# A change to a kernel

A Trainium2 kernel in raw Bass. Each change is traced through the code before it is run; then its result is given, and at the end why.

## The inputs

From the reference program:

~~~python
kernel_name = 'mk_gnn_preln_d2_gnn_r8_1c6ff8'
~~~

The reference program's inputs, by name, type and shape:

~~~text
x: float32 [1250, 512]
src: int32 [41250]
dst: int32 [41250]
edge_attr_128: float32 [41250, 128]
edge_attr_20: float32 [41250, 20]
edge_attr_4: float32 [41250, 4]
edge_weight: float32 [41250]
L0_gnn_W1: float32 [512, 640]
L0_gnn_b1: float32 [512]
L0_gnn_W2: float32 [512, 512]
L0_gnn_b2: float32 [512]
L0_gnn_W_ih: float32 [1536, 512]
L0_gnn_W_hh: float32 [1536, 512]
L0_gnn_b_ih: float32 [1536]
L0_gnn_b_hh: float32 [1536]
L0_gnn_gamma: float32 [512]
L0_gnn_beta: float32 [512]
L0_gnn_run_mean: float32 [512]
L0_gnn_run_var: float32 [512]
L1_gnn_w_in2f_s: float32 [128, 32]
L1_gnn_w_in2f_v: float32 [128, 32]
L1_gnn_W1: float32 [20, 32]
L1_gnn_b1: float32 [32]
L1_gnn_W2: float32 [32, 192]
L1_gnn_b2: float32 [192]
L1_gnn_w_f2o1_s: float32 [64, 128]
L1_gnn_w_f2o1_v: float32 [64, 128]
L1_gnn_w_f2o2_s: float32 [128, 128]
L1_gnn_w_f2o2_v: float32 [128, 128]
~~~

## The kernel

This version passes the check below. Parts that the changes do not touch are left out, as marked.

~~~python
import concourse.bass as bass
from concourse import mybir
from contextlib import ExitStack
P = 128
N, HD, ED = 1250, 512, 128
KC = HD // P
F, R = 32, 20
NE = 41250
GT = 4
GE = GT * P
NG = -(-NE // GE)
NT = NG * GT
CU = 4
# ... lines 14 to 19 left out
NC = 250
NCH = N // NC
NTL = 125
NTT = N // NTL
CB = 9
ROW = 136
# ... lines 26 to 31 left out
GP = 656
GATES = (CI - 1) * GP
assert GATES >= 2 * KC * 3 * HD and NG == CI * CU + 1 and NG % MU == 0 and NG == 2 * CI + 1 + 2 * NCH * KC and NG == CB * (2 * NCH - 1)
def need(engine, semaphore, value):
# ... lines 36 to 42 stand in the diff
        def sb(name, shape, dt=f32):
            return ctx.enter_context(nc.sbuf_tensor(name, shape, dt))
        def sem(name):
            return ctx.enter_context(nc.semaphore(name))
        xT = sb("xT", [P, KC, N])
# ... lines 48 to 54 stand in the diff
        whh = big[:, KC * 3 * HD:2 * KC * 3 * HD].rearrange("p (k n) -> p k n", k=KC)
        b_ih = sb("b_ih", [P, 3 * KC])
        b_hh = sb("b_hh", [P, 3 * KC])
        b_rz = sb("b_rz", [P, 2 * KC])
        bn = sb("bn", [P, 4, KC])
        bn_scale = sb("bn_scale", [P, KC])
# ... lines 61 to 68 left out
        src0 = sb("src0", [P, NT], i32)
        dst0 = sb("dst0", [P, NT], i32)
        dstm = sb("dstm", [P, NT], i32)
        src_f = sb("src_f", [P, NT])
        rel = sb("rel", [P, NT])
        fine = sb("fine", [P, NT])
        coarse = sb("coarse", [P, NT])
        y4 = sb("y4", [P, NT, 4])
        base_i = sb("base_i", [P, NG], i32)
        base_f = sb("base_f", [P, NG])
        base2_f = sb("base2_f", [P, NG])
        base2_i = sb("base2_i", [P, NG], i32)
        first_key = sb("first_key", [1, NG, 2])
# ... lines 82 to 88 stand in the diff
        zero = sb("zero", [P, 1])
        lane = sb("lane", [P, 1], i32)
        lane_f = sb("lane_f", [P, 1])
        slot_f = sb("slot_f", [P, 1])
        rank_f = sb("rank_f", [P, 1])
        digit_i = sb("digit_i", [P, 4, 1], i32)
# ... lines 95 to 97 left out
        offsets = sb("offsets", [P, COARSE, NG])
        oh_fine = sb("oh_fine", [P, 2, GT, FINE], bf16)
        oh_coarse = sb("oh_coarse", [P, 2, GT, COARSE], bf16)
        fine_T = sb("fine_T", [P, 2, P])
        spread = sb("spread", [P, 2, GT, COARSE])
        lows = sb("lows", [P, 2, GT, COARSE])
# ... lines 104 to 113 stand in the diff
        hid = aux[HID:HID + F + 1, 0:2 * GE]
        hid_ones = aux[HID + F:HID + F + 1, 0:2 * GE]
        scratch = sb("scratch", [P, N])
        hid_abs = scratch[HID:HID + F, 0:2 * GE]
        frow_t = sb("frow_t", [P, 2, GT, ROW])
        oh = sb("oh", [P, 2, GT, W])
        oh_sum = sb("oh_sum", [P, 2, W])
        idx = sb("idx", [P, CU, GT], i32)
# ... lines 122 to 128 stand in the diff
        def tile_slot(u, j):
            s = GT * (u % 2) + j
            return work[:, s, :] if u < 2 else second[:, s, :]
        def slots(first, count, width):
            return work[:, first:first + count, :].rearrange("p a b -> p (a b)")[:, 0:width]
        dev = big[:, 0:KC * N].rearrange("p (k n) -> p k n", k=KC)
        sq = big[:, KC * N:2 * KC * N].rearrange("p (k n) -> p k n", k=KC)
        std = big[:, 2 * KC * N:2 * KC * N + N]
# ... lines 137 to 140 left out
        counts = work[:, 4:8, :].rearrange("p a b -> p (a b)").bitcast(bf16)[:, 0:COARSE * NG].rearrange("p (c g) -> p c g", g=NG)
        setup_i = [key_row[:, 0, 0:P], key_row[:, 0, P:2 * P]]
# ... lines 143 to 156 left out
        key2, rel2, left2 = fine, coarse, src_f
        acc2 = aggT[:, 0:3, :]
        banks = [ctx.enter_context(nc.psum_tensor(f"bank{b}", [P, 512], f32)) for b in range(6)]
# ... lines 160 to 166 left out
        P_d = nc.dram_tensor("P_d", (N, HD), f32, kind="Internal").ap()
        G_d = nc.dram_tensor("G_d", (N, P), f32, kind="Internal").ap()
        rows_d = nc.dram_tensor("rows_d", (NT * P, ROW), f32, kind="Internal").ap()
        x_loaded, weights_loaded, edges_loaded, w2_loaded, big_loaded, x_again = (
            sem(k) for k in ("x_loaded", "weights_loaded", "edges_loaded", "w2_loaded", "big_loaded", "x_again"))
        keys_loaded = sem("keys_loaded")
        zeroed, prep_done, iota_done, stored = (sem(k) for k in ("zeroed", "prep_done", "iota_done", "stored"))
        bn_var, bn_std, miss_sum, miss_total, flag_set, flag2_set, agg_ready, acc2_ready = (
            sem(k) for k in ("bn_var", "bn_std", "miss_sum", "miss_total", "flag_set", "flag2_set", "agg_ready", "acc2_ready"))
        dve_link, pool_passed, pe_passed = sem("dve_link"), sem("pool_passed"), sem("pe_passed")
        ln = [{k: sem(f"ln{l}_{k}") for k in ("mean", "dev", "sq", "var", "std", "rstd", "norm", "done")} for l in range(2)]
# ... lines 178 to 184 stand in the diff
            sem("f_" + k) for k in ("ld", "h", "abs", "exp", "ln", "pos", "hid", "w", "roww", "rowy", "st"))
        gathered = [sem(f"gathered{u}") for u in range(CU)]
        ea_s = [sem("ea_s0"), sem("ea_s1")]
        c_idx, c_e, c_add, c_relu, c_oh, c_seg, c_acc = (sem("c_" + k) for k in ("idx", "e", "add", "relu", "oh", "seg", "acc"))
        l_ld, l_e, l_add, l_relu, l_oh, l_seg, l_acc, l_gat, l_idx, l_key = (
            sem("l_" + k) for k in ("ld", "e", "add", "relu", "oh", "seg", "acc", "gat", "idx", "key"))
        n_ld, n_idx, n_gat, n_prod, n_msg, n_oh, n_seg, n_acc = (
# ... lines 192 to 198 stand in the diff
            sem("m_" + k) for k in ("base", "spread", "idx", "prod", "msg", "rel", "oh", "seg", "acc"))
        o_mm1, o_ev, o_abs, o_exp, o_ln, o_pos, o_ssp, o_mm2, o_out = (
            sem("o_" + k) for k in ("mm1", "ev", "abs", "exp", "ln", "pos", "ssp", "mm2", "out"))
        WL, EL = 19, 6
        def beside_turn(i):
            return i, 2 * i, 2, 128 * i
        last_turn = (CI, NG - 1, 1, 128 * CI)
# ... lines 206 to 211 left out
        def _(sp):
            def load(dst, name, done):
                sp.dma_start(dst, a[name]).then_inc(done, 16)
            load(xT[:, :, :], "xT", x_loaded)
            load(wbuf[:, :, :], "w1h", weights_loaded)
# ... lines 217 to 223 stand in the diff
                load(bn[:, k, :], name, weights_loaded)
            load(w_in[:, 0, :], "w_in_s", weights_loaded)
# ... lines 226 to 231 stand in the diff
            load(wo2[:, 0, :], "wo2s", weights_loaded)
            load(wo2[:, 1, :], "wo2v", weights_loaded)
            def store_table(l, dram, width):
                with sp.Fori(0, NTT // 2) as i:
                    for q in range(2):
                        sp.wait_ge(tb[l]["out"], 2 * i + q + 1)
# ... lines 238 to 244 stand in the diff
                need(sp, t_rank, s)
# ... lines 246 to 271 stand in the diff
                filter_load(*beside_step(n))
            store_table(1, G_d, P)
            sp.wait_ge(f_st, 64 * NG)
            sp.dma_start(first_key[0:1, :, :], rows_d[0:NT * P:GE, P + 4:P + 6].rearrange("(o g) k -> o g k", o=1)).then_inc(m_base, 16)
            sp.wait_ge(ln[1]["done"], NCH)
            def row_load(g, u):
                need(sp, m_msg, g - MU + 1)
                need(sp, m_rel, g - MU + 1)
                sp.dma_start(rows[u], rows_d[ds(g * GE, GE), :].rearrange("(t p) r -> p t r", p=P)).then_inc(m_ld[u], 16)
            for u in range(MU):
                row_load(u, u)
            with sp.Fori(1, NG // MU) as i:
                for u in range(MU):
                    row_load(MU * i + u, u)
            sp.wait_ge(flag2_set, 1)
            missed = sp.value_load(flag2[0:1, 0:1], min_val=0, max_val=NT * P)
            with sp.If(missed != 0):
                with sp.Fori(0, NT) as t:
                    sp.wait_ge(n_acc, MCH * t + 1)
                    sp.dma_start(rows[0][:, 0, :], rows_d[ds(t * P, P), :]).then_inc(n_ld, 16)
            for c, (n0, nn) in enumerate(PIECES):
                sp.wait_ge(o_out, c + 1)
                sp.dma_start(out[:, :, n0:n0 + nn], xT[:, :, n0:n0 + nn]).then_inc(stored, 16)
# ... lines 295 to 301 stand in the diff
            nc.gpsimd.memset(aggT[:, :, :], 0.0).then_inc(agg_zeroed, 1)
            gp.wait_ge(edges_loaded, 16 * EL)
            for q in range(2):
                gp.wait_ge(tb[0][f"st{q}"], 16 * (NTT // 2))
            gp.wait_ge(s_off, 1)
            def scatter(s, f, nq, st, part):
                if part == 0:
# ... lines 309 to 311 left out
                    gp.sem_inc(pool_passed, 1)
                for j in range(GT):
                    gp.indirect_dma_start(rows_d[:, :], bass.IndirectOffsetOnAxis(ap=place[:, part, j:j + 1], axis=0),
                                          frow_t[:, part, j, :], None).then_inc(f_st, 16)
            def gather(g, u):
# ... lines 317 to 319 left out
                gp.sem_inc(pool_passed, 1)
# ... lines 321 to 336 left out
            missed = gp.value_load(flag[0:1, 0:1], min_val=0, max_val=NT * P)
            with gp.If(missed != 0):
                gp.wait_ge(c_seg, NG)
                with gp.Fori(0, NT) as t:
                    gp.wait_ge(l_acc, LCH * t + 1)
                    nc.gpsimd.tensor_copy(idx[:, 0, 0:1], src0[:, ds(t, 1)]).then_inc(l_idx, 1)
                    gp.wait_ge(l_idx, t + 1)
                    gp.sem_inc(pool_passed, 1)
# ... lines 345 to 349 left out
            for q in range(2):
                gp.wait_ge(tb[1][f"st{q}"], 16 * (NTT // 2))
            def gather2(g, u, n):
                need(gp, m_msg, g - MR + 1)
                gp.wait_ge(m_idx, g + 1)
                gp.sem_inc(pool_passed, 1)
# ... lines 356 to 364 left out
            missed = gp.value_load(flag2[0:1, 0:1], min_val=0, max_val=NT * P)
            with gp.If(missed != 0):
                with gp.Fori(0, NT) as t:
                    gp.wait_ge(n_acc, MCH * t + 1)
                    gp.wait_ge(n_ld, 16 * (t + 1))
                    gp.sem_inc(pool_passed, 1)
                    nc.gpsimd.tensor_copy(idx[:, 0, 0:1], rows[0][:, 0, P + 5:P + 6]).then_inc(n_idx, 1)
                    gp.wait_ge(n_idx, t + 1)
                    gp.sem_inc(pool_passed, 1)
# ... lines 374 to 376 left out
        def _(act):
            s = nc.scalar
            def norm_and_table(l, width, scale):
# ... lines 380 to 385 left out
                def rectify(c):
                    act.wait_ge(ln[l]["norm"], c + 1)
                    s.activation(hT[:, :, ds(c * NC, NC)], dev[:, :, ds(c * NC, NC)], ACT.Relu).then_inc(ln[l]["done"], 1)
                    act.wait_ge(ln[l]["done"], c + 1)
                    for q in range(2):
                        need(act, tb[l]["mm"], 2 * c + q - 1)
                        s.activation(stage[q][:, :, 0:NTL], hT[:, :, ds((2 * c + q) * NTL, NTL)], ACT.Copy).then_inc(tb[l]["stage"], 1)
                def tiles_out(c):
                    for q in range(2):
                        act.wait_ge(tb[l]["mm"], 2 * c + q + 1)
                        need(act, tb[l][f"st{q}"], 16 * c)
                        s.activation(tab[q][0:NTL, 0:width], banks[2 + q][0:NTL, 0:width], ACT.Copy, scale=scale).then_inc(tb[l]["out"], 1)
# ... lines 398 to 419 left out
            act.dma_start(base_i[:, :], a["base"].broadcast_to([P, NG])).then_inc(edges_loaded, 16)
            act.wait_ge(prep_done, 1)
            norm_and_table(0, HD, 1.0)
            act.wait_ge(bn_var, 1)
            s.activation(bn_scale[:, :], bn_scale[:, :], ACT.Sqrt).then_inc(bn_std, 1)
            act.wait_ge(weights_loaded, 16 * WL)
            s.preload_act_table_set("natural_log_exp_and_others")
            def fine_out(k, f, nq, st):
                act.wait_ge(t_tr, k + 1)
                need(act, t_look, k)
                s.activation(fine_T[:, 0:nq, :].rearrange("p q e -> p (q e)"), turned[:, 0:nq * P], ACT.Copy).then_inc(t_fT, 1)
            def hidden_abs(k, f, nq, st):
                h = hid_abs[:, 0:nq * GE]
                act.wait_ge(f_h, k + 1)
                need(act, f_hid, k)
                s.activation(h, pair_banks[HID:HID + F, 0:nq * GE], ACT.Abs, bias=fb1).then_inc(f_abs, 1)
            def hidden_exp(k, f, nq, st):
                h = hid_abs[:, 0:nq * GE]
                act.wait_ge(f_abs, k + 1)
                s.activation(h, h, ACT.Exp, scale=-1.0).then_inc(f_exp, 1)
            def hidden_ln(k, f, nq, st):
                h = hid_abs[:, 0:nq * GE]
                act.wait_ge(f_exp, k + 1)
                s.activation(h, h, ACT.Ln, bias=1.0).then_inc(f_ln, 1)
            def filters_out(k, f, nq, st):
                act.wait_ge(f_w, k + 1)
# ... lines 446 to 451 stand in the diff
                    s.activation(tile_slot(u, j), tile_slot(u, j), ACT.Relu).then_inc(c_relu, 1)
# ... lines 453 to 468 stand in the diff
                turn(i)
            relu(NG - 1, 0, range(GT))
            fine_out(*last_turn)
            hidden_abs(*last_turn)
            hidden_exp(*last_turn)
            hidden_ln(*last_turn)
            filters_out(*last_turn)
            act.wait_ge(flag_set, 1)
# ... lines 477 to 482 stand in the diff
                act.wait_ge(d_mm2, c + 1)
                for j in range(KC):
                    last = s.activation(agg2[:, j, :], banks[j // 2][:, 256 * (j % 2):256 * (j % 2) + NC], ACT.Copy)
# ... lines 486 to 506 left out
            def targets(g, u, n):
                act.wait_ge(m_ld[u], 16 * n)
                need(act, m_gat[u % MR], 64 * (gather_uses(u, n) - 1))
                s.activation(idx[:, u % MR, :], rows[u][:, :, P + 5], ACT.Copy).then_inc(m_idx, 1)
# ... lines 511 to 532 left out
        def _(dve):
            v = nc.vector
            chain = [0]
            def link(ins):
                chain[0] += 1
                ins.then_inc(dve_link, 1)
                dve.wait_ge(dve_link, chain[0])
# ... lines 540 to 545 left out
            v.memset(hid_ones, 1.0).then_inc(prep_done, 1)
            dve.wait_ge(iota_done, 2)
# ... lines 548 to 553 left out
            def layer_norm(l, beside):
                def less_mean(c):
                    dve.wait_ge(ln[l]["mean"], c + 1)
                    v.tensor_tensor(dev[:, :, ds(c * NC, NC)], xT[:, :, ds(c * NC, NC)], banks[0][:, 0:NC].unsqueeze(1).broadcast_to([P, KC, NC]),
                                    ALU.subtract).then_inc(ln[l]["dev"], 1)
                def scaled(c):
# ... lines 560 to 563 left out
                    v.tensor_tensor(dev[:, :, ds(c * NC, NC)], dev[:, :, ds(c * NC, NC)], r.unsqueeze(1).broadcast_to([P, KC, NC]), ALU.mult).then_inc(ln[l]["norm"], 1)
# ... lines 565 to 591 left out
            v.tensor_reduce(n_left[:, :], in_win, AX.X, ALU.add).then_inc(miss_sum, 1)
            dve.wait_ge(weights_loaded, 16 * WL)
# ... lines 594 to 596 left out
            v.tensor_scalar(bn_scale[:, :], bn[:, 3, :], BN_EPS, None, ALU.add).then_inc(bn_var, 1)
            dve.wait_ge(x_loaded, 16)
            def batch_hots(n, q):
                need(dve, s_count, n - 1)
                tiles = ds(n * CB * GT, CB * GT)
                v.tensor_tensor(hot_f[q], iota[:, 0:FINE].unsqueeze(1).broadcast_to([P, CB * GT, FINE]),
                                fine[:, tiles].unsqueeze(2).broadcast_to([P, CB * GT, FINE]), ALU.is_equal)
                v.tensor_tensor(hot_c[q], iota[:, 0:COARSE].unsqueeze(1).broadcast_to([P, CB * GT, COARSE]),
                                coarse[:, tiles].unsqueeze(2).broadcast_to([P, CB * GT, COARSE]), ALU.is_equal).then_inc(s_oh, 1)
# ... lines 606 to 608 left out
            def count_beside(c):
                batch_hots(2 * c, 0)
                if not isinstance(c, int) or c > 0:
                    count_out(2 * c - 1, 1)
                if not isinstance(c, int) or c < NCH - 1:
# ... lines 614 to 619 stand in the diff
            v.tensor_scalar(earlier[:, :], iota[:, 0:P], lane_f[:, :], None, ALU.is_lt)
            v.tensor_scalar(own_tile[:, :], iota[:, 0:GT], slot_f[:, :], None, ALU.is_equal)
# ... lines 622 to 627 stand in the diff
                v.tensor_tensor(oh_coarse[:, q:q + nq, :, :].rearrange("p q t k -> p (q t) k"), iota[:, 0:COARSE].unsqueeze(1).broadcast_to([P, nq * GT, COARSE]),
                                coarse[:, ds(g * GT, nq * GT)].unsqueeze(2).broadcast_to([P, nq * GT, COARSE]), ALU.is_equal).then_inc(done, 1)
            dve.wait_ge(s_hist, 2 * NCH - 1)
            flat_off, flat_cnt = offsets[:, :, :].rearrange("p c g -> p (c g)"), counts.rearrange("p c g -> p (c g)")
            v.tensor_reduce(total, counts, AX.X, ALU.add)
            link(v.tensor_tensor_scan(flat_off, flat_cnt, zero[:, :].broadcast_to([P, COARSE * NG]), 0.0, ALU.add, ALU.add))
            link(v.tensor_tensor(flat_off, flat_off, flat_cnt, ALU.subtract))
# ... lines 635 to 638 left out
            link(v.tensor_tensor(offsets[:, :, :], offsets[:, :, :], lead.unsqueeze(2).broadcast_to([P, COARSE, NG]), ALU.add))
            dve.wait_ge(bn_std, 1)
            link(v.reciprocal(bn_shift[:, :], bn_scale[:, :]))
            link(v.tensor_tensor(bn_scale[:, :], bn_shift[:, :], bn[:, 0, :], ALU.mult))
            link(v.tensor_tensor(bn_shift[:, :], bn_scale[:, :], bn[:, 2, :], ALU.mult))
            link(v.tensor_tensor(bn_shift[:, :], bn[:, 1, :], bn_shift[:, :], ALU.subtract))
# ... lines 645 to 647 left out
            def hots(s, f, nq, st):
                need(dve, t_tr, s)
                need(dve, t_low, 2 * s)
                one_hots(f, 0, nq, t_oh)
                need(dve, t_look, s)
# ... lines 653 to 666 stand in the diff
                                oh_coarse[:, 0:nq, :, :], ALU.mult).then_inc(t_low, 1)
                dve.wait_ge(t_low, 2 * s + 1)
                v.tensor_reduce(before[:, 0:nq, :], lows[:, 0:nq, :, :], AX.X, ALU.add).then_inc(t_low, 1)
            def hidden_max(s, f, nq, st):
                dve.wait_ge(f_abs, s + 1)
                need(dve, f_w, s)
                v.tensor_scalar(hid[0:F, 0:nq * GE], pair_banks[HID:HID + F, 0:nq * GE], fb1, 0.0, ALU.add, ALU.max).then_inc(f_pos, 1)
            def hidden_sum(s, f, nq, st):
                dve.wait_ge(f_pos, s + 1)
                dve.wait_ge(f_ln, s + 1)
                h = hid[0:F, 0:nq * GE]
                v.scalar_tensor_tensor(h, h, -LOG2, hid_abs[:, 0:nq * GE], ALU.add, ALU.add).then_inc(f_hid, 1)
            def settle(s, f, nq, st):
                need(dve, f_st, st)
                row = frow_t[:, 0:nq, :, :].rearrange("p q t r -> p (q t) r")
                v.tensor_copy(row[:, :, P:P + 4], y4[:, ds(f * GT, nq * GT), :])
                v.tensor_copy(row[:, :, P + 4], src_f[:, ds(f * GT, nq * GT)])
                v.tensor_copy(row[:, :, P + 5], dst0[:, ds(f * GT, nq * GT)]).then_inc(f_rowy, 1)
                dve.wait_ge(t_low, 2 * s + 2)
                dve.wait_ge(t_rank, s + 1)
                v.tensor_tensor(place[:, 0:nq, :], before[:, 0:nq, :], rank[:, 0:nq, :], ALU.add).then_inc(t_place, 1)
            def windows(g, u):
                need(dve, c_seg, g - 1)
                v.tensor_tensor(oh[:, u % 2, :, :], iota[:, 0:W].unsqueeze(1).broadcast_to([P, GT, W]),
# ... lines 691 to 696 stand in the diff
                        dve.wait_ge(gathered[u], 64 * n)
                    dve.wait_ge(c_e, GT * g + j + 1)
                    v.tensor_tensor(tile_slot(u, j), tile_slot(u, j), banks[j][:, :], ALU.add).then_inc(c_add, 1)
            def take_up(g, u):
                dve.wait_ge(c_seg, g + 1)
                need(dve, c_acc, 2 * g)
                if isinstance(g, int) and g == 0:
                    dve.wait_ge(agg_zeroed, 1)
                base = dve.value_load(base_i[0:1, ds(g, 1)], min_val=0, max_val=N - 1)
                v.tensor_tensor(aggT[:, :, ds(base, W)], aggT[:, :, ds(base, W)], seg[u % 2], ALU.add).then_inc(c_acc, 1)
                v.tensor_tensor(degree[:, ds(base, W)], degree[:, ds(base, W)], seg_deg[u % 2], ALU.add).then_inc(c_acc, 1)
            def block_of(g, u, n, begin, middle, end, first=False):
                windows(g, u)
# ... lines 710 to 715 stand in the diff
                end()
            def nothing():
                pass
            def turn(i):
                item = beside_turn(i)
                block_of(CU * i, 0, i + 1, lambda: hots(*item), nothing, lambda: ranks(*item, 0), isinstance(i, int))
# ... lines 722 to 727 stand in the diff
            block_of(NG - 1, 0, CI + 1, lambda: hots(*last_turn), nothing, lambda: ranks(*last_turn, 0))
            take_up(NG - 1, 0)
            own_offset(*last_turn)
            hidden_max(*last_turn)
            hidden_sum(*last_turn)
            settle(*last_turn)
            dve.wait_ge(c_acc, 2 * NG)
            missed = dve.value_load(flag[0:1, 0:1], min_val=0, max_val=NT * P)
# ... lines 736 to 742 stand in the diff
                    v.tensor_scalar(before[:, 0, 0:1], rel_t, 0.0, None, ALU.is_lt)
                    v.tensor_scalar(before[:, 0, 1:2], rel_t, float(W), None, ALU.is_ge)
                    v.tensor_scalar(before[:, 0, 2:3], dst_t, 1.0, None, ALU.add).then_inc(l_key, 1)
                    dve.wait_ge(l_key, 3 * t + 1)
                    v.tensor_tensor(before[:, 0, 3:4], before[:, 0, 0:1], before[:, 0, 1:2], ALU.add).then_inc(l_key, 1)
# ... lines 748 to 754 stand in the diff
                    for k in range(LCH):
                        dve.wait_ge(l_seg, LCH * t + k + 1)
                        for b, (n0, nn) in enumerate(PIECES):
                            if k < KC:
                                last = v.tensor_tensor(aggT[:, k, n0:n0 + nn], aggT[:, k, n0:n0 + nn], banks[1 + b][:, 0:nn], ALU.add)
                            else:
                                last = v.tensor_tensor(degree[:, n0:n0 + nn], degree[:, n0:n0 + nn], banks[1 + b][0:1, 0:nn], ALU.add)
                        last.then_inc(l_acc, 1)
                dve.wait_ge(l_acc, LCH * NT + 1)
            v.memset(zero[:, :], 0.0).then_inc(agg_ready, 1)
            dve.wait_ge(x_again, 16)
            with dve.Fori(0, NCH) as c:
                for j in range(KC):
                    q, n = j % 2, KC * c + j
                    x1, h = xT[:, j, ds(c * NC, NC)], hT[:, j, ds(c * NC, NC)]
                    r, z = gate[q]
                    cnd, dif = cand[q]
# ... lines 772 to 778 left out
                    settle(*item)
                    dve.wait_ge(d_sig, n + 1)
                    dve.wait_ge(d_n, n + 1)
                    v.scalar_tensor_tensor(cnd, banks[3 + 2 * q][:, 256:256 + NC], b_hh[:, 2 * KC + j:2 * KC + j + 1], r, ALU.add, ALU.mult).then_inc(d_hn, 1)
# ... lines 783 to 796 stand in the diff
            link(v.memset(acc2, 0.0))
            dve.wait_ge(m_spread, 1)
            link(v.tensor_scalar(base2_f[:, :], banks[7][:, 0:NG], float(N - 1), None, ALU.min))
            link(v.tensor_copy(base2_i[:, :], base2_f[:, :]))
            v.tensor_scalar(base2_f[:, :], base2_f[:, :], -1.0, None, ALU.mult).then_inc(m_start, 1)
            def messages(row, ft, m, pr, t, prod_sem, prod_n, done):
# ... lines 803 to 816 left out
                v.tensor_tensor(p3, vec, over_c(flt[3]), ALU.mult).then_inc(prod_sem, 1)
# ... lines 818 to 821 left out
                v.tensor_tensor(mb[:, :, :, 1], p3, ys.unsqueeze(3).broadcast_to([P, t, 3, F]), ALU.mult).then_inc(done, 1)
            def message_dve(g, u, n):
                dve.wait_ge(m_rel, g + 1)
                need(dve, m_seg, g - MR + 1)
                v.tensor_tensor(oh2[:, u % MR, :, :], iota[:, 0:W2].unsqueeze(1).broadcast_to([P, GT, W2]),
                                rel2[:, ds(g * GT, GT)].unsqueeze(2).broadcast_to([P, GT, W2]), ALU.is_equal).then_inc(m_oh, 1)
# ... lines 828 to 831 left out
            def take_up2(g, u):
                dve.wait_ge(m_seg, g + 1)
                need(dve, m_acc, g)
                base = dve.value_load(base2_i[0:1, ds(g, 1)], min_val=0, max_val=N - 1)
                v.tensor_tensor(acc2[:, :, ds(base, W2)], acc2[:, :, ds(base, W2)], seg2[u % MR], ALU.add).then_inc(m_acc, 1)
# ... lines 837 to 844 left out
            take_up2(NG - 2, MU - 2)
            take_up2(NG - 1, MU - 1)
            dve.wait_ge(m_acc, NG)
            v.tensor_scalar(in_win, rel2[:, :], float(W2), None, ALU.is_ge)
            link(v.tensor_scalar(left2[:, :], key2[:, :], float(N), None, ALU.is_lt))
            link(v.tensor_tensor(in_win, in_win, left2[:, :], ALU.mult))
            v.tensor_reduce(n_left[:, :], in_win, AX.X, ALU.add).then_inc(miss_sum, 1)
            link(v.tensor_scalar(left2[:, :], key2[:, :], 1.0, None, ALU.add))
            link(v.tensor_tensor(left2[:, :], left2[:, :], in_win, ALU.mult))
            link(v.tensor_scalar(left2[:, :], left2[:, :], -1.0, None, ALU.add))
            dve.wait_ge(miss_total, 2)
            v.tensor_copy(flag2[0:1, 0:1], banks[7][0:1, 0:1]).then_inc(flag2_set, 1)
# ... lines 857 to 868 stand in the diff
                        for b, (n0, nn) in enumerate(PIECES):
                            last = v.tensor_tensor(acc2[rows_k, k, n0:n0 + nn], acc2[rows_k, k, n0:n0 + nn], banks[1 + b][rows_k, 0:nn], ALU.add)
                        last.then_inc(n_acc, 1)
                dve.wait_ge(n_acc, MCH * NT + 1)
            v.memset(zero[:, :], 0.0).then_inc(acc2_ready, 1)
            for c, (n0, nn) in enumerate(PIECES):
                dve.wait_ge(o_abs, c + 1)
                need(dve, o_mm2, c)
                u = work[:, 1, 0:nn]
                v.tensor_scalar(u, banks[0][:, 0:nn], 0.125, 0.0, ALU.mult, ALU.max).then_inc(o_pos, 1)
                dve.wait_ge(o_pos, c + 1)
                dve.wait_ge(o_ln, c + 1)
                v.scalar_tensor_tensor(u, u, -LOG2, work[:, 0, 0:nn], ALU.add, ALU.add).then_inc(o_ssp, 1)
# ... lines 882 to 887 left out
        def _(pe):
            mm = nc.tensor.matmul
# ... lines 890 to 900 left out
            def table_tile(l, t, q):
                pe.wait_ge(tb[l]["stage"], t + 1)
# ... lines 903 to 910 left out
                last.then_inc(tb[l]["mm"], 1)
# ... lines 912 to 938 left out
            pe.wait_ge(prep_done, 1)
            pe.wait_ge(x_loaded, 16)
            pe.wait_ge(weights_loaded, 16 * WL)
            norm_and_table(0, lambda c, half: count(2 * c + half, half))
            pe.wait_ge(s_set, 1)
            mm(banks[7][:, 0:COARSE], others, start_c, start=True, stop=False)
            mm(banks[7][:, 0:COARSE], behind, total, start=False, stop=True).then_inc(s_corr, 1)
            pe.wait_ge(miss_sum, 1)
# ... lines 947 to 952 stand in the diff
                pe.wait_ge(t_oh, s + 1)
                need(pe, f_roww, s)
                for q in range(nq):
                    last = nc.tensor.transpose(turned[:, q * P:(q + 1) * P], oh_fine[:, q, :, :].rearrange("p t k -> p (t k)"), ident[:, :])
                last.then_inc(t_tr, 1)
            def look(s, f, nq, st):
                pe.wait_ge(t_spread, s + 1)
                pe.wait_ge(t_fT, s + 1)
                for q in range(nq):
                    last = mm(looked[:, q * GT * COARSE:(q + 1) * GT * COARSE], fine_T[:, q, :],
                              spread[:, q, :, :].rearrange("p t c -> p (t c)"), start=True, stop=True)
                last.then_inc(t_look, 1)
            def hidden_product(s, f, nq, st):
                pe.wait_ge(t_low, 2 * s + 1)
                pe.wait_ge(f_ld, 16 * s + 16)
                pe.sem_inc(pe_passed, 1)
                for q in range(nq):
                    last = mm(pair_banks[HID:HID + F, q * GE:(q + 1) * GE], fw1, feat_in[:, q * GE:(q + 1) * GE], start=True, stop=True)
                last.then_inc(f_h, 1)
            def filter_product(s, f, nq, st):
                pe.wait_ge(f_hid, s + 1)
# ... lines 974 to 984 stand in the diff
                    need(pe, c_acc, 2 * (g - 1))
                pe.wait_ge(c_relu, GT * g + j + 1)
                for k in range(KC):
                    mm(seg[u % 2][:, k, :], tile_slot(u, j)[:, k * P:(k + 1) * P], oh[:, u % 2, j, :],
                       start=(j == 0 and k == 0), stop=(j == GT - 1), skip_group_check=True)
                if j == GT - 1:
                    mm(seg_deg[u % 2], ones[:, 0:1], oh_sum[:, u % 2, :], start=False, stop=True, skip_group_check=True).then_inc(c_seg, 1)
            def block_of(g, u, n, tiles, first=False):
                for j in tiles:
                    edge_product(g, u, n, j)
                    if not first:
                        segment(g - 1, (u - 1) % CU, j)
            def turn(i):
# ... lines 998 to 1009 left out
                block_of(CU * i + 3, 3, 2 * i + 2, range(2, GT))
# ... lines 1011 to 1013 left out
            block_of(NG - 1, 0, 2 * CI + 1, range(GT))
            turn_fine(*last_turn)
            for j in range(GT):
                segment(NG - 1, 0, j)
            look(*last_turn)
            hidden_product(*last_turn)
            filter_product(*last_turn)
            pe.wait_ge(flag_set, 1)
            missed = pe.value_load(flag[0:1, 0:1], min_val=0, max_val=NT * P)
# ... lines 1023 to 1030 stand in the diff
                        if k:
                            pe.wait_ge(l_acc, LCH * t + k + 1)
                        for b, (n0, nn) in enumerate(PIECES):
                            if k < KC:
                                last = mm(banks[1 + b][:, 0:nn], work[:, 0, k * P:(k + 1) * P], ohf[:, n0:n0 + nn], start=True, stop=True)
                            else:
                                last = mm(banks[1 + b][0:1, 0:nn], ones[:, 0:1], ohf[:, n0:n0 + nn], start=True, stop=True)
                        last.then_inc(l_seg, 1)
            pe.wait_ge(agg_ready, 1)
            pe.wait_ge(w2_loaded, 32)
# ... lines 1041 to 1076 left out
            pe.wait_ge(tb[1]["out"], NTT)
            pe.wait_ge(m_base, 16)
            mm(banks[7][:, 0:NG], ones[0:1, :], first_key[0:1, :, 0], start=True, stop=True).then_inc(m_spread, 1)
# ... lines 1080 to 1095 left out
            mm(banks[7][:, 0:1], ones[:, :], n_left[:, :], start=True, stop=True).then_inc(miss_total, 1)
            pe.wait_ge(flag2_set, 1)
            missed = pe.value_load(flag2[0:1, 0:1], min_val=0, max_val=NT * P)
            with pe.If(missed != 0):
                with pe.Fori(0, NT) as t:
                    pe.wait_ge(n_msg, t + 1)
                    pe.wait_ge(n_oh, t + 1)
                    for k in range(MCH):
                        pe.wait_ge(n_acc, MCH * t + k + 1)
# ... lines 1105 to 1179 left out
~~~

## The check

Each version is built for the chip and then run in the instruction-level simulator with its race detector on. The run must end, and the outputs must be finite and agree with the reference within bounds. A version can fail by a data race, a semaphore race, a deadlock, NaN or inf, wrong values, a read of memory that it has not written, or a refusal by the build. The simulator fills memory that was never written with NaN and refuses most reads of bytes that still belong to an earlier tile. The race detector takes semaphore waits and drains, with what follows from them, as order. Queue order serves between TensorE's matmuls and transposes, except in the row-tile case below; on another engine it does not order a compute instruction's write after an earlier compute instruction's read, whatever the distance. It also counts as data races, when nothing orders them, two engines on one PSUM bank and 32-partition quadrant, reads included; two matmuls from different row tiles of one tiling mode into one bank and quadrant; and two Pool instructions in which different Q7 cores both read or both write the same 16 partitions, the cores being counted from each operand's start partition. A wait on an engine's compute instruction covers its earlier compute instructions. Most reads of SBUF or PSUM bytes last written under another tensor's name are refused, padding included.

## Change 1, to the kernel above

~~~diff
--- before.py
+++ after.py
@@ -36,7 +36,7 @@
     if not isinstance(value, int) or value > 0:
         engine.wait_ge(semaphore, value)
 def graph_kernel(nc, a, out):
-    f32, i32, bf16 = mybir.dt.float32, mybir.dt.int32, mybir.dt.bfloat16
+    f32, i32, bf16, f32r = mybir.dt.float32, mybir.dt.int32, mybir.dt.bfloat16, mybir.dt.float32r
     ALU, ACT, AX = mybir.AluOpType, mybir.ActivationFunctionType, mybir.AxisListType
     ds = bass.ds
     with ExitStack() as ctx:
@@ -48,7 +48,7 @@
         hT = sb("hT", [P, KC, N])
         aggT = sb("aggT", [P, KC, NW])
         wbuf = sb("wbuf", [P, KC, HD])
-        w1e = sb("w1e", [P, HD])
+        w1e = [sb("w1e_high", [P, HD], f32r), sb("w1e_low", [P, HD], f32r)]
         bias_row = sb("bias_row", [1, HD])
         big = sb("big", [P, GATES])
         wih = big[:, 0:KC * 3 * HD].rearrange("p (k n) -> p k n", k=KC)
@@ -82,7 +82,7 @@
         n_left = sb("n_left", [P, 1])
         flag = sb("flag", [1, 1], i32)
         flag2 = sb("flag2", [1, 1], i32)
-        iota = sb("iota", [P, N])
+        iota = sb("iota", [P, P])
         ones = sb("ones", [P, P])
         onesm = sb("onesm", [P, P])
         epsb = sb("epsb", [P, 1])
@@ -104,10 +104,11 @@
         rank = sb("rank", [P, 2, GT])
         before = sb("before", [P, 2, GT])
         place = sb("place", [P, 2, GT], i32)
-        eq = sb("eq", [P, 2, GT, P], bf16)
+        eq = sb("eq", [P, GT, P], bf16)
         key_row = sb("key_row", [P, 2, GE], i32)
         work = sb("work", [P, 8, HD])
-        ea = sb("ea", [P, 2, GE])
+        ea_high = sb("ea_high", [P, 2, GE], f32r)
+        ea_low = sb("ea_low", [P, 2, GE], f32r)
         aux = sb("aux", [P, NW])
         degree = aux[0:1, :]
         feat_in = aux[INP:INP + R, 0:2 * GE]
@@ -122,7 +123,10 @@
         in_win, tmp_e, srck = scratch[:, 0:NT], scratch[:, NT:2 * NT], scratch[:, 2 * NT:3 * NT].bitcast(i32)
         spare = offsets[:, :, :].rearrange("p c g -> p (c g)")
         dst_f, rcut = spare[:, 0:NT], spare[:, NT:2 * NT]
-        scratch_i = hT[:, 0, :].bitcast(i32)
+        ea = wbuf[:, 0:2, :]
+        wide_iota = wbuf[:, :, :].rearrange("p k n -> p (k n)")[:, GE:GE + N]
+        w1e_raw = frow_t[:, :, :, :].rearrange("p q t r -> p (q t r)")[:, 512:512 + HD]
+        scratch_i = hT[:, 0, 0:P].bitcast(i32)
         ohf = scratch
         eq_f = frow_t[:, :, :, :].rearrange("p q t r -> p (q t r)")
         second = xT[:, :, :].rearrange("p k n -> p (k n)")[:, 0:8 * HD].rearrange("p (s n) -> p s n", s=8)
@@ -178,7 +182,8 @@
         tb = [{k: sem(f"tab{l}_{k}") for k in ("stage", "mm", "out", "st0", "st1")} for l in range(2)]
         s_oh, s_count, s_hist, s_set, s_corr, s_off = (sem("s_" + k) for k in ("oh", "count", "hist", "set", "corr", "off"))
         s_lead = sem("s_lead")
-        agg_zeroed = sem("agg_zeroed")
+        agg_zeroed, t_half = sem("agg_zeroed"), sem("t_half")
+        c_high, c_low, w_low, l_high, l_low = (sem(k) for k in ("c_high", "c_low", "w_low", "l_high", "l_low"))
         t_key, t_oh, t_tr, t_fT, t_spread, t_look, t_low, t_place, t_rank = (
             sem("t_" + k) for k in ("key", "oh", "tr", "fT", "spread", "look", "low", "place", "rank"))
         f_ld, f_h, f_abs, f_exp, f_ln, f_pos, f_hid, f_w, f_roww, f_rowy, f_st = (
@@ -192,7 +197,7 @@
             sem("n_" + k) for k in ("ld", "idx", "gat", "prod", "msg", "oh", "seg", "acc"))
         d_mm2, d_agg2, d_rz, d_n, d_sig, d_hn, d_t, d_tanh, d_x1 = (
             sem("d_" + k) for k in ("mm2", "agg2", "rz", "n", "sig", "hn", "t", "tanh", "x1"))
-        d_s = [sem(f"d_s{k}") for k in range(4)]
+        d_s = sem("d_s")
         m_ld, m_gat = [sem(f"m_ld{u}") for u in range(MU)], [sem(f"m_gat{u}") for u in range(MR)]
         m_start = sem("m_start")
         m_base, m_spread, m_idx, m_prod, m_msg, m_rel, m_oh, m_seg, m_acc = (
@@ -217,7 +222,6 @@
             load(bias_row[:, :], "b1", weights_loaded)
             load(b_ih[:, :], "b_ih", weights_loaded)
             load(b_hh[:, :], "b_hh", weights_loaded)
-            load(w1e[:, :], "w1e", weights_loaded)
             load(fw1, "fw1", weights_loaded)
             load(fb1, "fb1", weights_loaded)
             for k, name in enumerate(("gamma", "beta", "run_mean", "run_var")):
@@ -226,6 +230,8 @@
             load(w_in[:, 1, :], "w_in_v", weights_loaded)
             load(fw2, "fw2", weights_loaded)
             load(wo1s[:, :], "wo1s", weights_loaded)
+            sp.wait_ge(prep_done, 1)
+            load(w1e_raw, "w1e", weights_loaded)
             sp.wait_ge(zeroed, 1)
             load(wo1v[0:64, 0, :], "wo1v", weights_loaded)
             load(wo1v[64:128, 1, :], "wo1v", weights_loaded)
@@ -238,7 +244,6 @@
                         sp.dma_start(dram[ds((2 * i + q) * NTL, NTL), :], tab[q][0:NTL, 0:width]).then_inc(tb[l][f"st{q}"], 16)
             store_table(0, P_d, HD)
             load(bias_row[:, :], "b2", w2_loaded)
-            load(wbuf[:, :, :], "w2", w2_loaded)
             def filter_load(s, f, nq, st):
                 need(sp, f_h, s)
                 sp.dma_start(feat_in[:, 0:nq * GE], a["fT"][:, ds(f * GE, nq * GE)]).then_inc(f_ld, 16)
@@ -246,26 +251,31 @@
                 sp.dma_start(key_row[:, 0:nq, :].rearrange("p q e -> p (q e)"),
                              a["keys"][:, ds(f * GE, nq * GE)].broadcast_to([P, nq * GE])).then_inc(t_key, 16)
             def edge_load(g, u):
-                need(sp, c_e, GT * (g - 1))
+                need(sp, c_low, g - 1)
                 sp.dma_start(ea[:, u % 2, :], a["eaT"][:, ds(g * GE, GE)]).then_inc(ea_s[u % 2], 16)
             def turn(i):
                 for u in range(CU):
                     edge_load(CU * i + u, u)
                     if u == 1:
                         filter_load(*beside_turn(i))
+            sp.wait_ge(tb[0]["mm"], NTT)
             sp.wait_ge(s_off, 1)
             turn(0)
             with sp.Fori(1, CI) as i:
                 turn(i)
             edge_load(NG - 1, 0)
             filter_load(*last_turn)
-            sp.wait_ge(c_e, NT)
+            sp.wait_ge(c_low, NG)
             sp.wait_ge(flag_set, 1)
             missed = sp.value_load(flag[0:1, 0:1], min_val=0, max_val=NT * P)
             with sp.If(missed != 0):
                 with sp.Fori(0, NT) as t:
                     sp.wait_ge(l_acc, LCH * t + 1)
                     sp.dma_start(ea[:, 0, 0:P], a["eaT"][:, ds(t * P, P)]).then_inc(l_ld, 16)
+            sp.wait_ge(c_e, NT)
+            with sp.If(missed != 0):
+                sp.wait_ge(l_e, NT)
+            load(wbuf[:, :, :], "w2", w2_loaded)
             sp.wait_ge(c_seg, NG)
             load(xT[:, :, :], "xT", x_again)
             with sp.Fori(0, NCH * KC) as n:
@@ -295,7 +305,7 @@
             sp.wait_ge(stored, 16 * len(PIECES))
         @block.gpsimd
         def _(gp):
-            nc.gpsimd.iota(scratch_i, pattern=[[1, N]], base=0, channel_multiplier=0).then_inc(iota_done, 1)
+            nc.gpsimd.iota(scratch_i, pattern=[[1, P]], base=0, channel_multiplier=0).then_inc(iota_done, 1)
             nc.gpsimd.iota(lane[:, :], pattern=[[0, 1]], base=0, channel_multiplier=1).then_inc(iota_done, 1)
             nc.gpsimd.memset(wo1v[:, :, :], 0.0).then_inc(zeroed, 1)
             gp.wait_ge(s_count, 2 * NCH - 1)
@@ -446,6 +456,10 @@
                 act.wait_ge(f_rowy, k + 1)
                 s.activation(frow_t[:, 0:nq, :, 0:P], pair_banks[:, 0:nq * GE].rearrange("p (q t r) -> p q t r", q=nq, t=GT),
                              ACT.Copy).then_inc(f_roww, 1)
+            def high(g, u, n):
+                act.wait_ge(ea_s[u % 2], 16 * n)
+                need(act, c_e, GT * (g - 1))
+                s.activation(ea_high[:, u % 2, :], ea[:, u % 2, :], ACT.Copy).then_inc(c_high, 1)
             def relu(g, u, tiles):
                 for j in tiles:
                     act.wait_ge(c_add, GT * g + j + 1)
@@ -453,16 +467,23 @@
             def turn(i):
                 item = beside_turn(i)
                 relu(CU * i, 0, range(2))
+                high(CU * i + 1, 1, 2 * i + 1)
                 fine_out(*item)
                 relu(CU * i, 0, range(2, GT))
-                relu(CU * i + 1, 1, range(GT))
+                relu(CU * i + 1, 1, range(2))
+                high(CU * i + 2, 2, 2 * i + 2)
+                relu(CU * i + 1, 1, range(2, GT))
                 hidden_abs(*item)
                 hidden_exp(*item)
                 relu(CU * i + 2, 2, range(2))
+                high(CU * i + 3, 3, 2 * i + 2)
                 hidden_ln(*item)
                 relu(CU * i + 2, 2, range(2, GT))
-                relu(CU * i + 3, 3, range(GT))
+                relu(CU * i + 3, 3, range(2))
+                high(CU * i + 4, 0, 2 * i + 3)
+                relu(CU * i + 3, 3, range(2, GT))
                 filters_out(*item)
+            high(0, 0, 1)
             turn(0)
             with act.Fori(1, CI) as i:
                 act.dma_start(big[:, ds((i - 1) * GP, GP)], a["gates"][:, ds((i - 1) * GP, GP)]).then_inc(big_loaded, 16)
@@ -477,6 +498,8 @@
             missed = act.value_load(flag[0:1, 0:1], min_val=0, max_val=NT * P)
             with act.If(missed != 0):
                 with act.Fori(0, NT) as t:
+                    act.wait_ge(l_ld, 16 * (t + 1))
+                    s.activation(ea_high[:, 0, 0:P], ea[:, 0, 0:P], ACT.Copy).then_inc(l_high, 1)
                     act.wait_ge(l_add, t + 1)
                     s.activation(work[:, 0, :], work[:, 0, :], ACT.Relu).then_inc(l_relu, 1)
             with act.Fori(0, NCH) as c:
@@ -614,6 +637,8 @@
                     batch_hots(2 * c + 1, 1)
                 count_out(2 * c, 0)
             layer_norm(0, count_beside)
+            link(v.tensor_copy(w1e[0][:, :], w1e_raw))
+            v.tensor_tensor(w1e[1][:, :], w1e_raw, w1e[0][:, :].bitcast(f32), ALU.subtract).then_inc(w_low, 1)
             v.tensor_copy(slot_f[:, :], digit_i[:, 1, :])
             link(v.scalar_tensor_tensor(rank_f[:, :], digit_i[:, 0, :], float(GT), digit_i[:, 1, :], ALU.mult, ALU.add))
             v.scalar_tensor_tensor(order, setup_i[0], float(GT), setup_i[1], ALU.mult, ALU.add)
@@ -622,6 +647,10 @@
             link(v.tensor_scalar(ident[:, :], iota[:, 0:P], lane_f[:, :], None, ALU.is_equal))
             v.tensor_scalar(behind, order, rank_f[:, :], None, ALU.is_gt)
             link(v.tensor_scalar(others, iota[:, 0:P], lane_f[:, :], None, ALU.not_equal))
+            def widen_iota():
+                for n in range(0, N, P):
+                    last = v.tensor_scalar(wide_iota[:, n:min(n + P, N)], iota[:, 0:min(P, N - n)], float(n), None, ALU.add)
+                return last
             def one_hots(g, q, nq, done):
                 v.tensor_tensor(oh_fine[:, q:q + nq, :, :].rearrange("p q t k -> p (q t) k"), iota[:, 0:FINE].unsqueeze(1).broadcast_to([P, nq * GT, FINE]),
                                 fine[:, ds(g * GT, nq * GT)].unsqueeze(2).broadcast_to([P, nq * GT, FINE]), ALU.is_equal)
@@ -653,14 +682,17 @@
                 v.tensor_tensor(spread[:, 0:nq, :, :], offsets[:, :, ds(f, nq)].rearrange("p c g -> p g c").unsqueeze(2).broadcast_to([P, nq, GT, COARSE]),
                                 own_tile[:, :].unsqueeze(1).unsqueeze(3).broadcast_to([P, nq, GT, COARSE]), ALU.mult).then_inc(t_spread, 1)
             def ranks(s, f, nq, st, q):
+                if q == 1:
+                    dve.wait_ge(t_half, s + 1)
                 if q == 0:
+                    if not isinstance(s, int) or s > 0:
+                        need(dve, t_rank, s)
                     need(dve, t_place, s)
                     dve.wait_ge(t_key, 16 * s + 16)
                 for j in range(GT):
-                    last = v.scalar_tensor_tensor(eq[:, q, j, :], key_row[:, q, j * P:(j + 1) * P], src_f[:, ds((f + q) * GT + j, 1)],
+                    last = v.scalar_tensor_tensor(eq[:, j, :], key_row[:, q, j * P:(j + 1) * P], src_f[:, ds((f + q) * GT + j, 1)],
                                                   earlier[:, :], ALU.is_equal, ALU.mult, accum_out=rank[:, q, j:j + 1])
-                if q == nq - 1:
-                    last.then_inc(t_rank, 1)
+                last.then_inc(t_rank if q == nq - 1 else t_half, 1)
             def own_offset(s, f, nq, st):
                 dve.wait_ge(t_look, s + 1)
                 v.tensor_tensor(lows[:, 0:nq, :, :], looked[:, 0:nq * GT * COARSE].rearrange("p (q t l) -> p q t l", q=nq, l=COARSE),
@@ -691,6 +723,10 @@
                                 rel[:, ds(g * GT, GT)].unsqueeze(2).broadcast_to([P, GT, W]), ALU.is_equal).then_inc(c_oh, 1)
                 dve.wait_ge(c_oh, 2 * g + 1)
                 v.tensor_reduce(oh_sum[:, u % 2, :], oh[:, u % 2, :, :].rearrange("p t w -> p w t"), AX.X, ALU.add).then_inc(c_oh, 1)
+            def low(g, u):
+                dve.wait_ge(c_high, g + 1)
+                need(dve, c_e, GT * (g - 1))
+                v.tensor_tensor(ea_low[:, u % 2, :], ea[:, u % 2, :], ea_high[:, u % 2, :].bitcast(f32), ALU.subtract).then_inc(c_low, 1)
             def add(g, u, n, tiles):
                 for j in tiles:
                     if j == 0:
@@ -710,6 +746,8 @@
                 begin()
                 add(g, u, n, range(2))
                 middle()
+                if not isinstance(g, int) or g < NG - 1:
+                    low(g + 1, u + 1)
                 add(g, u, n, range(2, GT))
                 if not first:
                     take_up(g - 1, u - 1)
@@ -722,6 +760,7 @@
                 block_of(CU * i + 1, 1, i + 1, lambda: own_offset(*item), nothing, lambda: ranks(*item, 1))
                 block_of(CU * i + 2, 2, i + 1, lambda: hidden_max(*item), nothing, nothing)
                 block_of(CU * i + 3, 3, i + 1, lambda: hidden_sum(*item), lambda: settle(*item), nothing)
+            low(0, 0)
             turn(0)
             with dve.Fori(1, CI) as i:
                 turn(i)
@@ -736,7 +775,8 @@
             with dve.If(missed != 0):
                 dve.wait_ge(t_place, CI + 1)
                 dve.wait_ge(f_hid, CI + 1)
-                dve.sem_inc(l_acc, 1)
+                dve.wait_ge(c_low, NG)
+                widen_iota().then_inc(l_acc, 1)
                 with dve.Fori(0, NT) as t:
                     dve.wait_ge(l_acc, LCH * t + 1)
                     rel_t, dst_t = rel[:, ds(t, 1)], dstm[:, ds(t, 1)]
@@ -748,7 +788,9 @@
                     dve.wait_ge(l_key, 3 * t + 2)
                     v.tensor_scalar(before[:, 1, 0:1], before[:, 0, 2:3], before[:, 0, 3:4], -1.0, ALU.mult, ALU.add).then_inc(l_key, 1)
                     dve.wait_ge(l_key, 3 * t + 3)
-                    v.tensor_scalar(ohf[:, :], iota[:, :], before[:, 1, 0:1], None, ALU.is_equal).then_inc(l_oh, 1)
+                    v.tensor_scalar(ohf[:, :], wide_iota, before[:, 1, 0:1], None, ALU.is_equal).then_inc(l_oh, 1)
+                    dve.wait_ge(l_high, t + 1)
+                    v.tensor_tensor(ea_low[:, 0, 0:P], ea[:, 0, 0:P], ea_high[:, 0, 0:P].bitcast(f32), ALU.subtract).then_inc(l_low, 1)
                     dve.wait_ge(l_gat, 16 * (t + 1))
                     dve.wait_ge(l_e, t + 1)
                     v.tensor_tensor(work[:, 0, :], work[:, 0, :], banks[0][:, :], ALU.add).then_inc(l_add, 1)
@@ -783,14 +825,14 @@
                     dve.wait_ge(d_hn, n + 1)
                     v.tensor_tensor(cnd, cnd, banks[3 + 2 * q][:, 0:NC], ALU.add).then_inc(d_t, 1)
                     dve.wait_ge(d_tanh, n + 1)
-                    v.tensor_tensor(dif, h, cnd, ALU.subtract).then_inc(d_s[0], 1)
-                    dve.wait_ge(d_s[0], n + 1)
-                    v.tensor_tensor(dif, dif, z, ALU.mult).then_inc(d_s[1], 1)
-                    dve.wait_ge(d_s[1], n + 1)
-                    v.tensor_tensor(dif, dif, cnd, ALU.add).then_inc(d_s[2], 1)
-                    dve.wait_ge(d_s[2], n + 1)
-                    v.scalar_tensor_tensor(dif, dif, bn_scale[:, j:j + 1], x1, ALU.mult, ALU.add).then_inc(d_s[3], 1)
-                    dve.wait_ge(d_s[3], n + 1)
+                    v.tensor_tensor(dif, h, cnd, ALU.subtract).then_inc(d_s, 1)
+                    dve.wait_ge(d_s, 4 * n + 1)
+                    v.tensor_tensor(dif, dif, z, ALU.mult).then_inc(d_s, 1)
+                    dve.wait_ge(d_s, 4 * n + 2)
+                    v.tensor_tensor(dif, dif, cnd, ALU.add).then_inc(d_s, 1)
+                    dve.wait_ge(d_s, 4 * n + 3)
+                    v.scalar_tensor_tensor(dif, dif, bn_scale[:, j:j + 1], x1, ALU.mult, ALU.add).then_inc(d_s, 1)
+                    dve.wait_ge(d_s, 4 * n + 4)
                     v.scalar_tensor_tensor(x1, dif, bn_shift[:, j:j + 1], h, ALU.add, ALU.add).then_inc(d_x1, 1)
             dve.wait_ge(d_x1, NCH * KC)
             layer_norm(1, lambda c: None)
@@ -857,12 +899,12 @@
             dve.wait_ge(flag2_set, 1)
             missed = dve.value_load(flag2[0:1, 0:1], min_val=0, max_val=NT * P)
             with dve.If(missed != 0):
-                dve.sem_inc(n_acc, 1)
+                widen_iota().then_inc(n_acc, 1)
                 with dve.Fori(0, NT) as t:
                     dve.wait_ge(n_gat, 16 * (t + 1))
                     dve.wait_ge(n_acc, MCH * t + 1)
                     messages(rows[0][:, 0:1, :], feat[0][:, 0:1, :], msg[0][:, 0:1, :], prod[:, 0:1, :], 1, n_prod, t + 1, n_msg)
-                    v.tensor_scalar(ohf[:, :], iota[:, :], left2[:, ds(t, 1)], None, ALU.is_equal).then_inc(n_oh, 1)
+                    v.tensor_scalar(ohf[:, :], wide_iota, left2[:, ds(t, 1)], None, ALU.is_equal).then_inc(n_oh, 1)
                     for k in range(MCH):
                         dve.wait_ge(n_seg, MCH * t + k + 1)
                         rows_k = slice(0, P if k < 2 else MSG - 2 * P)
@@ -947,6 +989,7 @@
             pe.wait_ge(s_lead, 1)
             mm(banks[7][:, 64:65], ones[:, :], n_left[:, :], start=True, stop=True).then_inc(miss_total, 1)
             pe.wait_ge(flag_set, 1)
+            pe.wait_ge(w_low, 1)
             pe.wait_ge(tb[0]["out"], NTT)
             pe.wait_ge(s_hist, 2 * NCH - 1)
             def turn_fine(s, f, nq, st):
@@ -974,11 +1017,15 @@
                 for j in range(nq * GT):
                     last = mm(pair_banks[:, j * P:(j + 1) * P], hid[:, j * P:(j + 1) * P], fw2, start=True, stop=True)
                 last.then_inc(f_w, 1)
+            def split_product(bank, slot, edges):
+                mm(bank[:, :], ea_high[:, slot, edges], w1e[0][:, :], start=True, stop=False)
+                mm(bank[:, :], ea_high[:, slot, edges], w1e[1][:, :], start=False, stop=False)
+                return mm(bank[:, :], ea_low[:, slot, edges], w1e[0][:, :], start=False, stop=True)
             def edge_product(g, u, n, j):
                 if j == 0:
-                    pe.wait_ge(ea_s[u % 2], 16 * n)
+                    pe.wait_ge(c_low, g + 1)
                 need(pe, c_add, GT * (g - 1) + j + 1)
-                mm(banks[j][:, :], ea[:, u % 2, j * P:(j + 1) * P], w1e[:, :], start=True, stop=True).then_inc(c_e, 1)
+                split_product(banks[j], u % 2, slice(j * P, (j + 1) * P)).then_inc(c_e, 1)
             def segment(g, u, j):
                 if j == 0:
                     pe.wait_ge(c_oh, 2 * g + 2)
@@ -1023,8 +1070,8 @@
             with pe.If(missed != 0):
                 with pe.Fori(0, NT) as t:
                     pe.wait_ge(l_acc, LCH * t + 1)
-                    pe.wait_ge(l_ld, 16 * (t + 1))
-                    mm(banks[0][:, :], ea[:, 0, 0:P], w1e[:, :], start=True, stop=True).then_inc(l_e, 1)
+                    pe.wait_ge(l_low, t + 1)
+                    split_product(banks[0], 0, slice(0, P)).then_inc(l_e, 1)
                     pe.wait_ge(l_oh, t + 1)
                     pe.wait_ge(l_relu, t + 1)
                     for k in range(LCH):
~~~

### Trace

Step 1, the hunks in order.
- Names: `f32r`. `w1e` becomes two f32r tensors. `iota` shrinks to [P, P]. `eq` loses its q axis. `ea` is replaced by `ea_high` and `ea_low`.
- Views: `ea`, `wide_iota` on `wbuf`; `w1e_raw` on `frow_t`; smaller `scratch_i`.
- Semaphores: `t_half`, `c_high`, `c_low`, `w_low`, `l_high`, `l_low` are added; four `d_s` become one.
- SP: w1e is loaded into `w1e_raw` after `prep_done`. The w2 load moves behind the edge phase. Edge loads wait on `c_low` and on `tb[0]["mm"]`.
- Pool: the iota is shorter.
- ACT: `high`, interleaved with `relu`, and one Copy in the fallback loop.
- DVE: w1e split, `widen_iota`, new waits and increments in `ranks`, `low`, fallback changes, `d_s` counts.
- PE: waits `w_low` and `c_low`; `split_product` issues three matmuls.

Step 2, sizes. Per partition, `iota` saves 1122*4 = 4488 bytes and `eq` saves 4*128*2 = 1024. `w1e` adds 2048, and the ea pair (8192) in place of 4096 adds 4096. Net growth is 632 bytes; no total can be formed. Semaphores grow by 6 - 3 = 3.

Step 3, w1e. Is the weight count still 19? One load is removed and one added on `weights_loaded`, so `16 * WL` still holds. `prep_done` is raised by DVE before its `dve.wait_ge(iota_done, 2)` and needs nothing from this load, so no cycle appears. DVE waits `weights_loaded` before `layer_norm(0, ...)`. `link` then orders the high copy before the subtraction. Could `settle` overwrite `frow_t` while the subtraction reads it? The next `link(v.scalar_tensor_tensor(rank_f...` waits for a later DVE instruction, which covers the subtraction. PE waits `w_low`. Whether setup still uses `eq_f` under this load is in omitted lines.

Step 4, constants. NG = ceil(41250/512) = 81, NT = 324, NCH = 5, KC = 4. From `NG == CI * CU + 1`, CI = 20, and 2*20 + 1 + 40 = 81 agrees.

Step 5, edge slots. `high(g)` needs `ea_s` count n. g=0 gives 1, g=1 gives 2*0+1 = 1, g=2 gives 2, g=3 gives 2, g=4 gives 3. At i=10, g=41 on slot 1 gives 21, its 21st use. At i=19, g=80 gives 41, the 41st use of slot 0. Does the load overwrite an unread slot? Load g waits `c_low >= g-1`, so `low(g-2)` is done, and it waited `c_high >= g-1`. Both readers are finished. `high(g)` waits `c_e >= 4*(g-1)`, so the products of g-2 have read `ea_high`. PE had waited `c_low >= g-1` before them, so DVE's read of the old `ea_high` is ordered as well. `low(g)` has the same `c_e` wait for `ea_low`.

Step 6, can this chain lock? In block g, DVE adds tiles 0 and 1, then `low(g+1)` waits `c_high >= g+2`. ACT issues `high(g+1)` after `relu(g, range(2))`, which those adds release. It needs `c_e >= 4g`, the products of g-1, already issued before block g on PE. SP's `edge_load` for g+1 itself waits `c_low >= g`. For g=0: `low(0,0)` needs `high(0,0,1)`, which ACT issues before its turn. For g=80, `g < NG - 1` is false, and 81 increments of each semaphore exist. No cycle.

Step 7, the matmuls. All pairs are f32r with f32r, K=128, N=512 fp32, one bank. start=True comes first and start=False on the other two, so the group adds high*high, high*low and low*high. The dropped term is small. DVE reads f32 bitcasts under the same tensor names, which is legal.

Step 8, `wbuf`. `ea` covers elements 0..1023, and SP waits `tb[0]["mm"] >= NTT` before overwriting w1h. `wide_iota` covers 512..1761, overlapping ea slot 1, but the fallback uses slot 0 only and widening waits `c_low >= NG`. w2 is loaded after `c_low`, `c_e` and, in the fallback, `l_e >= NT`. PE's last product there waits `l_low`, which covers DVE's last read of `wide_iota`. This closes.

Step 9, `d_s`. At n=0 the waits are 1, 2, 3, 4, and at n=19 they are 77, 78, 79, 80. Each step makes four increments, all on one queue, so the counts match.

Step 10, `ranks`. With one `eq`, q=0 and q=1 write the same bytes, hence `dve.wait_ge(t_half, s + 1)` at q=1. Who increments `t_half`? Only `last.then_inc(t_rank if q == nq - 1 else t_half, 1)` does.
- s=0, nq=2: q=0 raises `t_half` to 1, q=1 waits for 1, then `t_rank` = 1.
- s=10: `t_half` reaches 11, and the wait is for 11.
- s=19: `t_half` reaches 20, and the wait is for 20.
- `last_turn` is `(CI, NG - 1, 1, 128 * CI)`, so s=20 and nq=1. Its single call has q = 0 = nq - 1, so `t_rank` becomes 21 and `t_half` stays at 20.

Step 11, the gate phase. Groups 40..79 remain, two per step over 20 steps, as the assert's `2 * NCH * KC` says. `beside_step` and the rank calls are omitted, but is s fixed by printed code? `settle` waits `t_rank >= s + 1`, and `t_key` and `f_ld` wait for 16*s+16. Those counts already stand at 21 steps, so the next step must be s=21 for the waits to guard its own data. For nq=2 `t_rank` rises only in a call with q=1, so that call must exist. `t_half` is a new name, so no unchanged omitted line can raise it.
At s=21, q=0 raises `t_half` from 20 to 21. q=1 then waits for `t_half >= 22`. The next increment is in the following step, behind this wait on the same DVE queue. DVE stops for ever. SP's last waits and the output stage never finish.

Step 12, is anything met before it? The new `need(dve, t_rank, s)` at q=0 asks for 21 at s=21, which holds. At `last_turn` it asks for 20, which holds. The earlier edge phase showed no unordered access in the printed lines.

Step 13, weighing. The off-by-one in `t_half` after the one-group turn is independent of schedule and of the data-dependent fallback. The `frow_t` staging of w1e against omitted setup lines is only a possibility. The forecast is a hang on DVE at the first gate-phase step with q=1.

Verdict before the run: it deadlocks (chance of passing: 4 in 100).

### Result

The version deadlocked.

~~~text
DeadlockException: Deadlock detected!
simulate(): machine quiescent with 40 timeline(s) still parked — deadlock:
  Core 0: DVE waits for an instruction of its own.
  The program has branches, so an instruction said to be still to come may never run.
  Core 0: DVE is stuck at I-6391 (FusedRegOps, just before kernel.py:693): t_half (Sem156) is 21 and must be >= 22. DVE I-2939 (Tenso
~~~

## Trying a fix

Step 11 found this fault: `t_half` (Sem156) stands at 21 where DVE needs 22, the count for s=21. The message is cut after "Tenso". The repair must supply the increment that the one-group turn s=20 never makes; doing so inside `ranks` keeps `s + 1` true everywhere.

~~~diff
--- before.py
+++ after.py
@@ -694,4 +694,6 @@
                                                   earlier[:, :], ALU.is_equal, ALU.mult, accum_out=rank[:, q, j:j + 1])
                 last.then_inc(t_rank if q == nq - 1 else t_half, 1)
+                if nq == 1:
+                    dve.sem_inc(t_half, 1)
             def own_offset(s, f, nq, st):
                 dve.wait_ge(t_look, s + 1)
~~~

After s=20 `t_half` is 21, so q=0 at s=21 makes it 22 and the wait at q=1 passes only once that write has completed. The added increment follows the wait for 20 on the same queue and reads no data, so no semaphore race is expected. No memory or semaphore is added. The remaining risk is a fault in the gate phase, the second layer or the values, which the hang hid. Chance of passing: 80 in 100.

The patched version passed the check.

The run confirms that the hang is gone and that no second fault stood behind it in the simulated run; the patched version was not run on a chip. The patch cures the fault: the wait and the one-slot `eq` stay, and no overlap or part of the change is given up. The try says that the repair must supply the missing increment, which is too strong: awaiting `s` in place of `s + 1` in the steps after s=20 would match the increments too. No other printed place needs the same mend. The hunks passed together; no run tested one alone, so none is proven singly.

## Why change 1 failed

The rule comes from the code: `dve.wait_ge(t_half, s + 1)` counts steps, but in the failing version `t_half` counts only steps with two groups. A wait by step number needs an increment from each step, or increments that come to the same total by that wait.

Before the change, `eq` had a q axis, so the two groups wrote different bytes and needed no order between them. Its reuse in the next step was held by `need(dve, t_place, s)`, since `settle` waits `t_rank` first.

A chip would hang as well (not run). The Trainium skill, in "Debugging Trainium Hangs", names unsatisfiable semaphore waits as a cause of hangs.

The trace in hindsight. The forecast of the trace was right, and by the real cause; steps 10 and 11 decide it, and both hold. Step 11 rested on left-out lines: s=21 and the q=1 call were inferred from the printed waits, and the message bears both out. The doubt in step 3 about `w1e_raw` and unseen setup lines is met by the patched version, which keeps that staging and shows no race in the simulator; this says nothing about a chip.

To carry over. When a semaphore is awaited by the overall step number, count its increments through every kind of step, above all a lone odd one in the middle, and on to the first wait after it.
